# Last dense slot of the second layer: even-expert sum accumulated in place in the output tile

A Trainium2 kernel in raw Bass, reviewed for correctness before it was run.

## The reference

~~~python
import numpy as np
import jax
import jax.numpy as jnp
def _softmax(x, axis=-1):
    return jax.nn.softmax(x, axis=axis)
def _gelu(x):
    return jax.nn.gelu(x, approximate=True)
def _silu(x):
    return jax.nn.silu(x)
def _sigmoid(x):
    return jax.nn.sigmoid(x)
def _layernorm(x, axis=-1, eps=1e-05):
    m = jnp.mean(x, axis=axis, keepdims=True)
    v = jnp.var(x, axis=axis, keepdims=True)
    return (x - m) / jnp.sqrt(v + eps)
def _scatter_add(tgt, idx, src, axis=0):
    return tgt.at[idx].add(src)
def _segment_sum(src, seg, n):
    return jax.ops.segment_sum(src, seg, n)
kernel_name = 'mk_xattn_ffn_d1_seqx_r4_441925'
def setup_inputs(seed: int=0):
    np.random.seed(seed)
    _w = jnp.asarray
    def _rec_inputs():
        import jax
        import jax.numpy as jnp
        _rk = jax.random.key(seed)
        x = 7.22e-05 + 1 * jax.random.normal(jax.random.fold_in(_rk, 1), (2, 1024, 256), jnp.float32)
        _lenS = 1024 - jax.random.randint(jax.random.fold_in(_rk, 7), (2,), 0, max(1, 1024 // 4) + 1, jnp.int32)
        _lenS2 = 64 - jax.random.randint(jax.random.fold_in(_rk, 8), (2,), 0, max(1, 64 // 4) + 1, jnp.int32)
        _ctx_1024P = jax.random.normal(jax.random.fold_in(_rk, 11), (2, 16, 256), jnp.float32)
        _ctx_1024c = jax.random.dirichlet(jax.random.fold_in(_rk, 511), 0.3 * jnp.ones((16,), jnp.float32), (2, 64))
        _ctx_1024t = jnp.einsum('bsk,bkd->bsd', _ctx_1024c, _ctx_1024P)
        _ctx_1024t = _ctx_1024t * jax.lax.rsqrt(jnp.mean(jnp.square(_ctx_1024t)) + 1e-12) * 0.953939
        ctx_1024 = 4.13588e-05 + 0.999923 * (_ctx_1024t + 0.3 * jax.random.normal(jax.random.fold_in(_rk, 611), (2, 64, 256), jnp.float32))
        _validS = jnp.arange(1024)[None, :] < _lenS[:, None]
        _validS2 = jnp.arange(64)[None, :] < _lenS2[:, None]
        _causal = jnp.tril(jnp.ones((1024, 1024), dtype=bool))
        mask_BxSxS2_ik1 = jnp.where(jnp.broadcast_to(_validS2[:, None, :], (2, 1024, 64)), 1, 0).astype(jnp.int32)
        return (x, ctx_1024, mask_BxSxS2_ik1)
    x, ctx_1024, mask_BxSxS2_ik1 = _rec_inputs()
    def _L0_xattn_setup():
        import jax, jax.numpy as jnp
        import numpy as np
        N_HEADS = 16
        D_MODEL = 256
        D_K = D_MODEL // N_HEADS
        B, S = (4, 512)
        NEG_INF = -1000000000.0
        def _proj(x, W, b):
            y = jnp.einsum('bsd,ed->bse', x, W) + b
            Bx, Sx, _ = y.shape
            return y.reshape(Bx, Sx, N_HEADS, D_K).transpose(0, 2, 1, 3)
        key = jax.random.key(seed)
        ks = jax.random.split(key, 12)
        scale = 1.0 / np.sqrt(D_MODEL)
        inp = {'query': jax.random.normal(ks[0], (B, S, D_MODEL), jnp.float32), 'key': jax.random.normal(ks[1], (B, S, D_MODEL), jnp.float32), 'value': jax.random.normal(ks[2], (B, S, D_MODEL), jnp.float32), 'mask': jax.random.randint(ks[3], (B, S, S), 0, 2, jnp.int32), 'Wq': jax.random.normal(ks[4], (D_MODEL, D_MODEL), jnp.float32) * scale, 'bq': jnp.zeros((D_MODEL,), jnp.float32), 'Wk': jax.random.normal(ks[5], (D_MODEL, D_MODEL), jnp.float32) * scale, 'bk': jnp.zeros((D_MODEL,), jnp.float32), 'Wv': jax.random.normal(ks[6], (D_MODEL, D_MODEL), jnp.float32) * scale, 'bv': jnp.zeros((D_MODEL,), jnp.float32), 'Wo': jax.random.normal(ks[7], (D_MODEL, D_MODEL), jnp.float32) * scale, 'bo': jnp.zeros((D_MODEL,), jnp.float32)}
        return inp
    _L0_xattn_all = _L0_xattn_setup()
    _L0_xattn_in = {k: v for k, v in _L0_xattn_all.items() if k in ('Wq', 'bq', 'Wk', 'bk', 'Wv', 'bv', 'Wo', 'bo')}
    del _L0_xattn_all
    def _L0_ffn_setup():
        import jax, jax.numpy as jnp
        import numpy as np
        TAU = 1.0
        K_ROUTE = 3
        EPS = 1e-08
        def _route_combine_weights(x_addr, U, k, tau):
            z = x_addr @ U.T
            topv, topi = jax.lax.top_k(z, k)
            w = jax.nn.softmax(topv / (tau + EPS), axis=1)
            N, L = z.shape
            rows = jnp.arange(N)[:, None]
            return jnp.zeros((N, L), z.dtype).at[rows, topi].add(w)
        def _mixture(inp, C, W):
            L = W.shape[0]
            y = jnp.zeros((inp.shape[0], W.shape[1]), inp.dtype)
            for e in range(L):
                y = y + C[:, e:e + 1] * (inp @ W[e].T)
            return y
        key = jax.random.key(seed)
        ks = jax.random.split(key, 8)
        B, T, D_in, H, D_out, L, d_addr = (8, 2048, 256, 256, 256, 12, 64)
        def unit_rows(k, L_, d_):
            U = jax.random.normal(k, (L_, d_), dtype=jnp.float32)
            U = U - U.mean(axis=1, keepdims=True)
            return U / (jnp.linalg.norm(U, axis=1, keepdims=True) + EPS)
        def norm_tape(k, shape):
            W = jax.random.normal(k, shape, dtype=jnp.float32)
            n = jnp.sqrt(jnp.sum(W * W, axis=tuple(range(1, W.ndim)), keepdims=True)) + 1e-12
            return W / n
        x = jax.random.normal(ks[0], (B, T, D_in), dtype=jnp.float32)
        P_w = jax.random.normal(ks[1], (d_addr, D_in), dtype=jnp.float32) / np.sqrt(D_in)
        U1 = unit_rows(ks[2], L, d_addr)
        U2 = unit_rows(ks[3], L, d_addr)
        U3 = unit_rows(ks[4], L, d_addr)
        W1 = norm_tape(ks[5], (L, H, D_in))
        W2 = norm_tape(ks[6], (L, D_out, H))
        b2 = norm_tape(ks[7], (L, D_out))
        return {'x': x, 'P_w': P_w, 'U1': U1, 'U2': U2, 'U3': U3, 'W1': W1, 'W2': W2, 'b2': b2}
    _L0_ffn_all = _L0_ffn_setup()
    _L0_ffn_in = {k: v for k, v in _L0_ffn_all.items() if k in ('P_w', 'U1', 'U2', 'U3', 'W1', 'W2', 'b2')}
    del _L0_ffn_all
    return {'x': x, 'ctx_1024': ctx_1024, 'mask_BxSxS2_ik1': mask_BxSxS2_ik1, 'L0_xattn_Wq': _L0_xattn_in['Wq'], 'L0_xattn_bq': _L0_xattn_in['bq'], 'L0_xattn_Wk': _L0_xattn_in['Wk'], 'L0_xattn_bk': _L0_xattn_in['bk'], 'L0_xattn_Wv': _L0_xattn_in['Wv'], 'L0_xattn_bv': _L0_xattn_in['bv'], 'L0_xattn_Wo': _L0_xattn_in['Wo'], 'L0_xattn_bo': _L0_xattn_in['bo'], 'L0_ffn_P_w': _L0_ffn_in['P_w'], 'L0_ffn_U1': _L0_ffn_in['U1'], 'L0_ffn_U2': _L0_ffn_in['U2'], 'L0_ffn_U3': _L0_ffn_in['U3'], 'L0_ffn_W1': _L0_ffn_in['W1'], 'L0_ffn_W2': _L0_ffn_in['W2'], 'L0_ffn_b2': _L0_ffn_in['b2']}
def reference(x, ctx_1024, mask_BxSxS2_ik1, L0_xattn_Wq, L0_xattn_bq, L0_xattn_Wk, L0_xattn_bk, L0_xattn_Wv, L0_xattn_bv, L0_xattn_Wo, L0_xattn_bo, L0_ffn_P_w, L0_ffn_U1, L0_ffn_U2, L0_ffn_U3, L0_ffn_W1, L0_ffn_W2, L0_ffn_b2):
    import jax
    import jax.numpy as jnp
    def _L0_xattn_ref(query, key, value, mask, Wq, bq, Wk, bk, Wv, bv, Wo, bo):
        import jax, jax.numpy as jnp
        import numpy as np
        N_HEADS = 16
        D_MODEL = 256
        D_K = D_MODEL // N_HEADS
        B, S = (4, 512)
        NEG_INF = -1000000000.0
        def _proj(x, W, b):
            y = jnp.einsum('bsd,ed->bse', x, W) + b
            Bx, Sx, _ = y.shape
            return y.reshape(Bx, Sx, N_HEADS, D_K).transpose(0, 2, 1, 3)
        q = _proj(query, Wq, bq)
        k = _proj(key, Wk, bk)
        v = _proj(value, Wv, bv)
        scores = jnp.einsum('bhqd,bhkd->bhqk', q, k) / jnp.sqrt(jnp.float32(D_K))
        m = mask[:, None, :, :]
        scores = jnp.where(m == 0, jnp.float32(NEG_INF), scores)
        p_attn = jax.nn.softmax(scores, axis=-1)
        x = jnp.einsum('bhqk,bhkd->bhqd', p_attn, v)
        x = x.transpose(0, 2, 1, 3).reshape(query.shape[0], -1, D_MODEL)
        return jnp.einsum('bsd,ed->bse', x, Wo) + bo
    def _L0_ffn_ref(x, P_w, U1, U2, U3, W1, W2, b2):
        import jax, jax.numpy as jnp
        import numpy as np
        TAU = 1.0
        K_ROUTE = 3
        EPS = 1e-08
        def _route_combine_weights(x_addr, U, k, tau):
            z = x_addr @ U.T
            topv, topi = jax.lax.top_k(z, k)
            w = jax.nn.softmax(topv / (tau + EPS), axis=1)
            N, L = z.shape
            rows = jnp.arange(N)[:, None]
            return jnp.zeros((N, L), z.dtype).at[rows, topi].add(w)
        def _mixture(inp, C, W):
            L = W.shape[0]
            y = jnp.zeros((inp.shape[0], W.shape[1]), inp.dtype)
            for e in range(L):
                y = y + C[:, e:e + 1] * (inp @ W[e].T)
            return y
        B, T, D = x.shape
        xf = x.reshape(B * T, D)
        xa = xf @ P_w.T
        C1 = _route_combine_weights(xa, U1, K_ROUTE, TAU)
        C2 = _route_combine_weights(xa, U2, K_ROUTE, TAU)
        C3 = _route_combine_weights(xa, U3, K_ROUTE, TAU)
        h = jax.nn.gelu(_mixture(xf, C1, W1), approximate=False)
        y = _mixture(h, C2, W2) + C3 @ b2
        return y.reshape(B, T, -1)
    x = x + _L0_xattn_ref(_layernorm(x, axis=-1), ctx_1024, ctx_1024, mask_BxSxS2_ik1, L0_xattn_Wq, L0_xattn_bq, L0_xattn_Wk, L0_xattn_bk, L0_xattn_Wv, L0_xattn_bv, L0_xattn_Wo, L0_xattn_bo)
    x = x + _L0_ffn_ref(_layernorm(x, axis=-1), L0_ffn_P_w, L0_ffn_U1, L0_ffn_U2, L0_ffn_U3, L0_ffn_W1, L0_ffn_W2, L0_ffn_b2)
    return x
_drawn_inputs = setup_inputs
def setup_inputs(seed=0):
    import zlib
    import numpy as np
    out = dict(_drawn_inputs(seed))
    spreads = {'L0_xattn_bq': (0.0, 0.364),
     'L0_xattn_bk': (0.0, 0.8),
     'L0_xattn_bv': (0.0, 0.1),
     'L0_xattn_bo': (0.0, 0.1)}
    factors = {'L0_ffn_U1': 8.0, 'L0_ffn_U2': 8.0, 'L0_ffn_W1': 8.0, 'L0_ffn_W2': 8.0}
    for name, (base, spread) in spreads.items():
        noise = np.random.default_rng([zlib.crc32(name.encode()), seed]).standard_normal(out[name].shape)
        drawn = base * np.exp(spread * noise) if base else spread * noise
        out[name] = jnp.asarray(drawn.astype(out[name].dtype))
    for name, factor in factors.items():
        out[name] = (out[name] * factor).astype(out[name].dtype)
    return out
~~~

## The kernel before

This version passed the check below.

Parts that the change does not touch are left out, as marked.

~~~python
from contextlib import ExitStack
import concourse.bass as bass
from concourse import mybir
ALU = mybir.AluOpType
ACT = mybir.ActivationFunctionType
AX_X = mybir.AxisListType.X
F32 = mybir.dt.float32
F32R = mybir.dt.float32r
BF16 = mybir.dt.bfloat16
I32 = mybir.dt.int32
U32 = mybir.dt.uint32
P = 128
MASKED = -2.0 ** 99
LN_EPS = 1e-5
TOP_K = 3
def xattn_ffn_kernel(nc: bass.Bass, x, mask, ctx_t, wq_t, bq, wk_t, bk, wv_t, bv, wo_t, bo,
                     p_w, u_t, w1_t, w2_t, b2, out):
    BATCH, SEQ, D = x.shape
    KEYS = mask.shape[2]
    HEADS = 16
    DK = D // HEADS
    C = D // P
    TPB = SEQ // P
    T = BATCH * TPB
    EXPERTS = w1_t.shape[1]
    PAIRS = EXPERTS // 2
    ROUTES = 3 * EXPERTS
    HPC = P // DK
    HP = HEADS // 2
    VW = DK + 1
    CHUNKS = 2 * PAIRS
    RING = 3
    SCALE = float(DK) ** -0.5
    HPG = HPC // 2
    HALF = P // 2
    KBD = 7
    V_SET = KBD + 2 * BATCH
    SETUP = V_SET + 2
    ROW = 32
    SUMS = EXPERTS + 1
    BANK = (0, 1, 2, 3, 4, 6)
    assert 2 * KEYS == P and C == 2 and EXPERTS % 2 == 0
    S1, S = 8, 12
    AT, GATE, ROW_W = D, D + 1, D + 16
    REGION = (S + 1) * P
    ZERO_ROW = EXPERTS * REGION
    LISTED = (S1, S)
    BLOCKS = tuple((n * P * TOP_K + EXPERTS * (P - 1)) // P for n in LISTED)
    FIRST = (0, BLOCKS[0], BLOCKS[0] + BLOCKS[1])
    NOWHERE = 1 << 20
    assert (REGION // P) * EXPERTS <= 256
    LOADS, OUTS, HT, Y_BANK = 8, 8, 3, (3, 4, 6)
    BATCH_REGS, MORE_REGS = 24, 8
    PE_TAILS = (2, 6, 10)
    POOL_TAILS = tuple(t for t in range(S) if t not in PE_TAILS)
    TABLE = 15
    XS = 2
    HS, SUM_LOADS, TAIL_LOADS = 4, 4, 8
    EARLY = 8
    SLOTS = tuple((0, t) for t in range(S1, T)) + tuple((1, t) for t in range(S, T))
    DENSE = T - S1
    EARLY_SLOTS, MID = 2, 9
    EARLY_BANK = (7, 0, 1)
    TAIL_BANK = (5, 7)
    SENT = (8, 9, 10, 0, 1, 11, 2, 3, 4, 5, 6, 7)
    C3_AT = (10, 12, 14, 16, 19, 21, 23, 25, 28, 30, 32, 34, 37, 39, 41, 43)
    C3_SPLIT = (8, 17, 26, 35)
    ROUTE = ((0, 4), (4, 4), (S1, EARLY_SLOTS))
    FOUND, INDEXED, LESSENED, PLACED, SUMMED, WEIGHED, CHOSEN, STEPS = 1, 2, 3, 4, 5, 7, 8, 9
    DENSE_AT, BIAS_AT = S, S + len(SLOTS) - EARLY_SLOTS
    LATE_TOPS = BIAS_AT + T
    LATE_LESS, LATE_SUMMED, LATE_WEIGHED = 1, 2, 4
    RANKS_OF = (2, 3)
    with ExitStack() as ctx:
        def sb(name, shape, dt=F32):
            return ctx.enter_context(nc.sbuf_tensor(name, shape, dt))
        def sem(name):
            return ctx.enter_context(nc.semaphore(name))
# ... lines 79 to 101 left out
        with nc.sbuf_tensor("xd_0", [P, 2, 4, C, P], F32R) as xd_0:
# ... lines 103 to 110 left out
        with nc.sbuf_tensor("late_rows", [P, 2 * half_keys], F32) as late_rows:
            pass
        with nc.sbuf_tensor("xd_1", [P, 2, 2, C, P], F32R) as xd_1:
            pass
        kbd_hh = sb("kbd_hh", [P, BATCH, C, 2, HPG, KEYS], F32R)
        with nc.sbuf_tensor("xd_2", [P, 2, 2, C, P], F32R) as xd_2:
# ... lines 117 to 123 left out
        with nc.sbuf_tensor("below_xs_0", [P, EARLY, C, 2 * D], F32), \
                nc.sbuf_tensor("xs_0", [P, XS, TOP_K, ROW_W], F32) as xs_0:
            pass
        with nc.sbuf_tensor("below_xs_2", [P, EARLY + 2, C, 2 * D], F32), \
                nc.sbuf_tensor("xs_2", [P, XS, TOP_K, ROW_W], F32) as xs_2:
            pass
        w_h = sb("w_h", [P, CHUNKS, C, 2 * D], F32R)
        with nc.sbuf_tensor("below_xs_1", [P, EARLY, C, 2 * D], F32), \
                nc.sbuf_tensor("xs_1", [P, XS, TOP_K, ROW_W], F32) as xs_1:
            pass
        with nc.sbuf_tensor("below_xs_3", [P, EARLY + 2, C, 2 * D], F32), \
                nc.sbuf_tensor("xs_3", [P, XS, TOP_K, ROW_W], F32) as xs_3:
# ... lines 136 to 143 left out
        with nc.sbuf_tensor("bt", [P, 2, HT, C, P], F32R) as bt:
            pass
        with nc.sbuf_tensor("mid", [P, 2 * TOP_K * D], F32) as mid:
# ... lines 147 to 184 left out
        list_rows = [nc.dram_tensor(f"list_rows{i}", (ZERO_ROW + P, ROW_W), F32) for i in range(2)]
        y_token = [nc.dram_tensor(f"y_token{i}", (LISTED[i] * P * TOP_K, D), F32) for i in range(2)]
# ... lines 187 to 193 left out
        base += T * EXPERTS
        c_d = per_tile[:, base:base + len(SLOTS) * EXPERTS].bitcast(F32).rearrange("p (s e) -> p s e", s=len(SLOTS))
        base += len(SLOTS) * EXPERTS
        row_at = []
        for n in LISTED:
# ... lines 199 to 202 left out
        def xs(t):
            return xs_parts[t // XS][:, t % XS, :, :]
        stage_f = stage[:, :, :, :].rearrange("p r c n -> p (r c n)")
        prob_f, prob_tf, s_df = flat(prob), flat(prob_t), flat(s_d)
# ... lines 207 to 220 left out
        tail_in = [wide(stage_f, i) for i in range(4)] + sum_in
        assert len(block_in) == LOADS and len(y_out) == OUTS
        assert len(tail_in) == TAIL_LOADS and len(sum_in) == SUM_LOADS and len(hs_rows) == HS
        xd_h, xd_l = ([w[:, part, i, :, :] for w, n in ((xd_0, 4), (xd_1, 2), (xd_2, 2)) for i in range(n)]
                      for part in range(2))
# ... lines 226 to 229 left out
        w2_l, w1_l = (w_l[:, a:b, :, :].rearrange("p n c o -> p (n c o)") for a, b in ((PAIRS, CHUNKS), (0, PAIRS)))
        consts = flat(wv_sb)
        region_of, marks, w_step = (consts[:, i * 16:i * 16 + EXPERTS] for i in range(3))
        lane, lane_row = consts[:, 48:49], consts[:, 49:50]
        row_end, row_count, blocks_of, block_end, region_left, ended = (
            consts[:, 64 + i * 16:64 + i * 16 + EXPERTS] for i in range(6))
        ended_left, ended_w = (consts[:, 160 + i * 16:160 + i * 16 + EXPERTS] for i in range(2))
        left = consts[:, 192:193]
        table_cols = consts[:, 256:256 + 3 * ROW]
        square = flat(wk_sb)[:, 0:EXPERTS * EXPERTS].rearrange("p (a b) -> p a b", a=EXPERTS)
        up_to = flat(wk_sb)[:, 160:160 + EXPERTS * EXPERTS].rearrange("p (a b) -> p a b", a=EXPERTS)
        int_row = bv_sb[:, :].bitcast(I32)
        end_row = [int_row[0:1, i * 16:i * 16 + EXPERTS] for i in range(2)]
        table_rows = [int_row[0:2, 32 + i * 64:32 + i * 64 + BLOCKS[i]] for i in range(2)]
        sum1 = [w[:, :, :].rearrange("p c t -> p (c t)") for w in xf_t]
        sum2 = [xn[:, :], xn_t[:, :, :].rearrange("p c t -> p (c t)")]
        h_in = a_n
        h = xf[:, :]
        banks = ctx.enter_context(nc.psum_tensor("banks", [P, 8, 512], F32))
        ps_s = banks[:, 0:2, :].rearrange("p b (h k) -> p (b h) k", k=KEYS)
        ps_pt = banks[:, 2:4, :].rearrange("p b n -> p (b n)").rearrange("p (j t) -> p j t", t=P)
        ps_v = banks[:, 4, 0:HP * 2 * VW]
        ps_x = halves(banks[:, 5, 0:D])
        ps_a = halves(banks[:, 6, 0:D])
        ps_o = banks[:, 6, 0:D]
        ps_q = halves(banks[:, 7, 0:D])
        ps_g = banks[:, 6, 0:C * ROUTES].rearrange("p (c r) -> p c r", c=C)
        def bank_of(slot, pair):
            return EARLY_BANK[(slot * PAIRS + pair) % len(EARLY_BANK)] if slot < EARLY_SLOTS else BANK[pair]
        def sums_of(slot):
            return sum1 if EARLY_SLOTS <= slot < DENSE else sum2
        ps_t = ps_x
        ps_yb = banks[:, 5, 0:D]
        LAST_Z = T - 3
        ps_z = [banks[:, 4, 384:384 + ROUTES], banks[:, 7, D + P:D + P + ROUTES]]
        ps_rank = [banks[:, b, at:at + n * EXPERTS].rearrange("p (t e) -> p t e", t=n)
                   for b, at, n in ((4, 448, 4), (7, 128, S))]
        ps_end = [banks[:, b, 448:448 + EXPERTS] for b in (4, 7)]
        ps_table = [banks[0:3 * ROW, b, 0:P] for b in (4, 7)]
        ps_c3 = banks[0:3 * ROW, 7, 0:P]
        def place_high_keys(engine, b, signal):
            engine.tensor_tensor(kbd_hh[:, b, :, :, :, :].rearrange("p c g h k -> p (c g) h k"),
                                 kt_hh[:, :, :, b * KEYS:(b + 1) * KEYS].rearrange("p c g k -> p (c g) k").unsqueeze(2)
                                 .to_broadcast([P, 2 * C, HPG, KEYS]),
                                 head_in[:, :].unsqueeze(1).unsqueeze(3).to_broadcast([P, 2 * C, HPG, KEYS]),
                                 ALU.mult).then_inc(signal, 1)
        def place_low_keys(engine, b, signal):
            engine.tensor_tensor(kbd_l[:, b, :, :, :],
                                 kt_l[:, :, b * KEYS:(b + 1) * KEYS].unsqueeze(2).to_broadcast([P, C, HPC, KEYS]),
                                 head_of[:, :].unsqueeze(1).unsqueeze(3).to_broadcast([P, C, HPC, KEYS]),
                                 ALU.mult).then_inc(signal, 1)
        def mask_keys(engine, b, signal):
            engine.wait_ge(mask_in[b], 16)
            engine.tensor_scalar(mask_bias[:, b * TPB:(b + 1) * TPB, :], mask_all[:, b * TPB:(b + 1) * TPB, :],
                                 0, MASKED, ALU.is_equal, ALU.mult).then_inc(signal, 1)
        x_in = [sem(f"x_in{i}") for i in range(4)]
        k_in, q_in, v_in, o_in, ffn_in = (sem(n) for n in ("k_in", "q_in", "v_in", "o_in", "ffn_in"))
        mask_in = [sem(f"mask_in{b}") for b in range(BATCH)]
        ctx_in, bq_in = sem("ctx_in"), sem("bq_in")
        w_in = [sem(f"w_in{r}") for r in range(RING)]
        bv_in, bo_in = sem("bv_in"), sem("bo_in")
# ... lines 291 to 340 left out
        c3t_done, c3t_copied = sem("c3t_done"), sem("c3t_copied")
        y_done, y_added = sem("y_done"), sem("y_added")
        pair_done, acc = sem("pair_done"), sem("acc")
        h_ready, ht_done = sem("h_ready"), sem("ht_done")
        h_hi, h_lo = sem("h_hi"), sem("h_lo")
# ... lines 346 to 352 left out
        def rings(first, last, i, ring):
            return len([n for n in range(first, last) if n % ring == i])
        def tail_count(t):
            return 16 * (rings(0, FIRST[2], t % TAIL_LOADS, LOADS) + t // TAIL_LOADS + 1)
        block = ctx.enter_context(nc.Block())
        @block.sync
        def _(sp):
            sp.dma_start(wk_sb[:, :, :], rows(wk_t)).then_inc(k_in, 16)
            sp.dma_start(x_all[:, 0:1, :], x_dram[0][:, 0:1, :]).then_inc(x_in[0], 16)
            sp.dma_start(wq_sb[:, :, :], rows(wq_t)).then_inc(q_in, 16)
            sp.dma_start(x_all[:, 1:2, :], x_dram[0][:, 1:2, :]).then_inc(x_in[1], 16)
            sp.dma_start(mask_all[:, 0:TPB, :], mask_dram[0]).then_inc(mask_in[0], 16)
            sp.dma_start(wv_sb[:, :, :], rows(wv_t)).then_inc(v_in, 16)
            sp.dma_start(bv_sb[:, :], bv.partition_broadcast(P)).then_inc(bv_in, 16)
            sp.dma_start(bo_sb[:, :], bo.partition_broadcast(P)).then_inc(bo_in, 16)
            sp.dma_start(x_all[:, 2:TPB, :], x_dram[0][:, 2:TPB, :]).then_inc(x_in[2], 16)
            sp.dma_start(wo_sb[:, :, :], rows(wo_t)).then_inc(o_in, 16)
            sp.dma_start(pw_sb[:, :], p_w).then_inc(ffn_in, 16)
# ... lines 371 to 373 left out
            sp.dma_start(mask_all[:, TPB:T, :], mask_dram[1]).then_inc(mask_in[1], 16)
            sp.dma_start(x_all[:, TPB:T, :], x_dram[1]).then_inc(x_in[3], 16)
            def load_weights(n):
                layer, pair = n // PAIRS, n % PAIRS
# ... lines 378 to 444 left out
            def store(t):
                sp.dma_start(out_dram[:, t // TPB, t % TPB, :], x_all[:, t, :]).then_inc(stored, 16)
            all_sent(1)
            for t in range(S + TAIL_LOADS):
# ... lines 449 to 455 left out
            for slot in range(DENSE, len(SLOTS)):
                sp.wait_ge(acc, SUMS * slot + SUMS)
                sp.wait_ge(y_added, T)
                store(SLOTS[slot][1])
            sp.wait_ge(stored, 16 * T)
        @block.gpsimd
        def _(pool):
# ... lines 463 to 490 left out
            def inverse_deviation2(t):
# ... lines 492 to 498 left out
                pool.tensor_scalar(shift2[:, :], mean_var2[:, 0:1], rstd2[:, 0:1], -1.0,
                                   ALU.mult, ALU.mult).then_inc(shift2_ready, 1)
            def add_output_bias(t):
                pool.wait_ge(xn_ready, t + 1)
                pool.tensor_tensor(x_all[:, t, :], x_all[:, t, :], bo_sb[:, :], ALU.add).then_inc(xb_ready, 1)
            def split_weights(n):
                pool.wait_ge(w_hi, n + 1)
# ... lines 506 to 645 left out
        def _(act):
# ... lines 647 to 687 left out
            def normalise2(t):
# ... lines 689 to 691 left out
                if t < S1:
                    nc.scalar.activation(xs(t)[:, :, 0:D], x_all[:, t:t + 1, :].to_broadcast([P, TOP_K, D]),
                                         ACT.Identity, bias=shift2[:, 0:1], scale=rstd2[:, 0:1]).then_inc(xf_ready, 1)
                else:
                    nc.scalar.activation(xf[:, :], x_all[:, t, :], ACT.Identity, bias=shift2[:, 0:1],
                                         scale=rstd2[:, 0:1]).then_inc(xf_ready, 1)
            def copy_xf(t):
                act.wait_ge(xft_done, t + 1)
                if t > 1:
                    act.wait_ge(z_done, t - 1)
                nc.scalar.activation(xf_t[t % 2][:, :, :], ps_t, ACT.Copy).then_inc(xf_copied, 1)
                if t >= S1:
                    if t == S1:
                        act.wait_ge(kbd_set, 3)
                        act.wait_ge(v_done, BATCH)
                    if t == S1 + 4:
                        act.wait_ge(s_done, S1)
                    nc.scalar.activation(xd_h[t - S1], ps_t, ACT.Copy).then_inc(xd_hi, 1)
            def copy_z(t):
                act.wait_ge(z_done, t + 1)
                if t == 0:
                    act.wait_ge(mask_set, 1)
                    act.wait_ge(setup_dve, KBD)
                nc.scalar.activation(z_all[:, t, :], ps_z[t // LAST_Z], ACT.Copy).then_inc(z_copied, 1)
            def first_pair(slot):
                layer, t = SLOTS[slot]
                sums = sums_of(slot)
                if slot > 0:
                    act.wait_ge(acc, SUMS * slot)
                else:
                    act.wait_ge(q_done, T)
                act.wait_ge(pair_done, PAIRS * slot + 1)
                if slot < EARLY_SLOTS:
                    act.wait_ge(route, STEPS * len(ROUTE))
                else:
                    act.wait_ge(dense_placed, 4)
                for e in range(2):
                    nc.scalar.activation(sums[e], banks[:, bank_of(slot, 0), e * D:(e + 1) * D], ACT.Copy,
                                         scale=c_d[:, slot, e:e + 1]).then_inc(acc, 1)
            def exponentials(n):
                act.wait_ge(route, STEPS * n + LESSENED)
                count = ROUTE[n][1]
                nc.scalar.activation(top_e[:, 0:count, :], top_d[:, 0:count, :], ACT.Exp).then_inc(e_ready, 1)
            act.wait_ge(consts_set, 6)
            nc.scalar.activation(ident_b[:, :], ident[:, :], ACT.Copy).then_inc(ident_b_set, 1)
            copy_xt(0)
            act.wait_ge(setup_dve, 3)
            for half in range(2):
                nc.scalar.activation(kt_hh[half * HALF:(half + 1) * HALF, :, 0, :].bitcast(F32R),
                                     kt[0:HALF, :, :], ACT.Copy).then_inc(kt_hh_set, 1)
            act.wait_ge(bq_in, 16)
            q_high(0)
            copy_xt(1)
            q_high(1)
            exp_scores(0)
            copy_xt(2)
            act.wait_ge(o_in, 16)
            nc.scalar.activation(wo_h[:, :, :], wo_sb[:, :, :], ACT.Copy).then_inc(wo_hi, 1)
            act.wait_ge(ffn_in, 80)
            act.wait_ge(consts_set, 10)
            for i in range(3):
                r = slice(i * ROW, i * ROW + EXPERTS)
                nc.scalar.activation(b2_hhl[r, :], b2_sb[r, :], ACT.Copy).then_inc(b2_hi, 1)
            copy_pt(0)
            q_high(2)
            exp_scores(1)
            copy_xt(3)
# ... lines 759 to 816 left out
            def gelu(t):
                slot = t - S1
                act.wait_ge(acc, SUMS * slot + SUMS)
                if t > S:
                    act.wait_ge(ht_done, t - S)
# ... lines 822 to 825 left out
            def gelu_rows(t):
# ... lines 827 to 835 left out
                else:
                    act.wait_ge(acc, SUMS * (t - S1) + SUMS)
                    src = h_early[t - S1] if t - S1 < EARLY_SLOTS else h_in[:, :]
                hs = hs_rows[n % HS]
# ... lines 840 to 911 left out
        def _(dve):
            def statistics(t, parts, dst, done, ready, waited):
                dve.bn_stats(parts[:, :], x_all[:, t, :]).then_inc(done, 1)
                dve.wait_ge(done, t + 1)
                dve.memset(waited[:, :], 0.0)
# ... lines 917 to 924 left out
            def normalise1(t):
# ... lines 926 to 928 left out
                dve.tensor_scalar(xn[:, :], x_all[:, t, :], mean_var[:, 0:1], rstd[:, 0:1],
                                  ALU.subtract, ALU.mult).then_inc(xn_ready, 1)
            def q_low(t):
                dve.wait_ge(q_hi, 2 * t + 2)
# ... lines 933 to 949 left out
            def divide_by_sum(t):
# ... lines 951 to 956 left out
                dve.tensor_tensor(a_n[:, :].rearrange("p (h v) -> p h v", v=DK), pv[:, :, 0:DK],
                                  r_sum[:, :].unsqueeze(2).to_broadcast([P, HEADS, DK]),
                                  ALU.mult).then_inc(a_ready, 1)
            def a_low(t):
                dve.wait_ge(a_hi, t + 1)
# ... lines 962 to 964 left out
            def add_attention(t):
                dve.wait_ge(o_done, t + 1)
                dve.wait_ge(xb_ready, t + 1)
                dve.tensor_tensor(x_all[:, t, :], ps_o, x_all[:, t, :], ALU.add).then_inc(x2_ready, 1)
            def find_top(n):
                first, count = ROUTE[n]
# ... lines 971 to 992 left out
            def weigh_top(n):
# ... lines 994 to 1000 left out
                if first < S1:
                    for i in range(0, count, XS):
                        ins = dve.tensor_tensor(xs_parts[(first + i) // XS][:, :, :, GATE], e[:, i:i + XS, :],
                                                e_rec[:, i:i + XS].unsqueeze(2).to_broadcast([P, XS, TOP_K]), ALU.mult)
                    ins.then_inc(route, 1)
                else:
                    dve.tensor_tensor(top_d[:, 0:count, :], e, e_rec[:, 0:count].unsqueeze(2)
                                      .to_broadcast([P, count, TOP_K]), ALU.mult).then_inc(route, 1)
            def choose(i, count, signal, at):
                dve.wait_ge(signal, at)
# ... lines 1011 to 1019 left out
            def rows_of(i, first, count, l, signal, at):
                dve.wait_ge(rank_done, i + 1)
                dve.tensor_tensor(at_rank[:, 0:count, :, :], at_e[:, 0:count, :, :],
                                  ps_rank[l][:, 0:count, :].unsqueeze(3).to_broadcast([P, count, EXPERTS, TOP_K]),
                                  ALU.mult).then_inc(rank_used, 1)
                dve.wait_ge(signal, at)
                with nc.allow_low_precision(reason="whole numbers up to 256"):
# ... lines 1027 to 1040 left out
            def early_spread(n):
# ... lines 1042 to 1045 left out
                dve.tensor_tensor(at_rank[:, 0:count, :, :], at_e[:, 0:count, :, :],
                                  top_d[:, 0:count, :].unsqueeze(2).to_broadcast([P, count, EXPERTS, TOP_K]),
                                  ALU.mult).then_inc(route, 1)
                dve.wait_ge(route, STEPS * n + CHOSEN)
                dve.tensor_reduce(c_d[:, first - S1:first - S1 + count, :], at_rank[:, 0:count, :, :], AX_X,
                                  ALU.add).then_inc(route, 1)
            def xd_low(t):
# ... lines 1053 to 1066 left out
            def table_counts(i):
# ... lines 1068 to 1074 left out
                dve.tensor_tensor(square, up_to, blocks_of.unsqueeze(1).to_broadcast([P, EXPERTS, EXPERTS]),
                                  ALU.mult).then_inc(table, 1)
                dve.tensor_scalar(region_left, blocks_of, float(-P), float(REGION), ALU.mult,
                                  ALU.add).then_inc(table, 1)
                dve.wait_ge(table, at + 6)
                dve.tensor_reduce(block_end, square, AX_X, ALU.add).then_inc(table, 1)
            def table_places(i):
# ... lines 1082 to 1084 left out
                dve.wait_ge(table, at + 9)
                dve.tensor_tensor(ended_left, ended, region_left, ALU.mult).then_inc(table, 1)
                dve.tensor_tensor(ended_w, ended, w_step, ALU.mult).then_inc(table, 1)
                dve.wait_ge(table, at + 10)
                dve.tensor_reduce(left, ended_left, AX_X, ALU.add).then_inc(table, 1)
# ... lines 1090 to 1096 left out
                dve.wait_ge(table_t, i + 1)
                dve.tensor_copy(table_rows[i], ps_table[i][0:2, 0:BLOCKS[i]]).then_inc(table, 1)
            def split_low(n):
                dve.wait_ge(w_hi, n + 1)
                dve.tensor_tensor(w_l[:, n, :, :], stage[:, n % RING, :, :], w_h[:, n, :, :].bitcast(F32),
                                  ALU.subtract).then_inc(w_split_late, 1)
            def sum_pair(slot, pair):
                layer, t = SLOTS[slot]
                sums = sums_of(slot)
                dve.wait_ge(pair_done, PAIRS * slot + pair + 1)
                for e in (2 * pair, 2 * pair + 1):
                    product = banks[:, bank_of(slot, pair), (e % 2) * D:(e % 2 + 1) * D]
                    dve.wait_ge(acc, SUMS * slot + (2 if pair == 1 else e - 1))
                    dve.scalar_tensor_tensor(out=sums[e % 2], in0=product, scalar=c_d[:, slot, e:e + 1],
                                             in1=sums[e % 2], op0=ALU.mult, op1=ALU.add).then_inc(acc, 1)
            def last_sum(slot):
                layer, t = SLOTS[slot]
                if slot < EARLY_SLOTS:
                    dve.wait_ge(pv_done, T)
                    dve.wait_ge(acc, SUMS * slot + EXPERTS)
                    dve.tensor_tensor(h_early[slot], sum2[0], sum2[1], ALU.add).then_inc(acc, 1)
                elif layer == 0:
                    if slot == EARLY_SLOTS:
                        dve.wait_ge(at_done, T)
                    elif t <= S:
                        dve.wait_ge(hs_ready, SENT.index(t - 1) + 1)
                    if t > S:
                        dve.wait_ge(h_ready, t - S)
                    dve.wait_ge(acc, SUMS * slot + EXPERTS)
                    dve.tensor_tensor(h_in[:, :], sum1[0], sum1[1], ALU.add).then_inc(acc, 1)
                else:
                    dve.wait_ge(acc, SUMS * slot + EXPERTS - 1)
                    dve.tensor_tensor(x_all[:, t, :], x_all[:, t, :], sum2[0], ALU.add).then_inc(d_half, 1)
                    dve.wait_ge(acc, SUMS * slot + EXPERTS)
                    dve.wait_ge(d_half, t - S + 1)
                    dve.tensor_tensor(x_all[:, t, :], x_all[:, t, :], sum2[1], ALU.add).then_inc(acc, 1)
            def sum_pairs(slot, pairs):
                for pair in pairs:
                    sum_pair(slot, pair)
                    if pair == PAIRS - 1:
                        last_sum(slot)
            dve.wait_ge(x_in[0], 16)
            stats1(0)
            normalise1(0)
            dve.wait_ge(ctx_in, 32)
            dve.tensor_copy(ctx_dup[:, :, :, :, :],
                            ctx_sb[:, :, :].rearrange("p c (b k) -> p (c b) k", b=BATCH).unsqueeze(2)
                            .to_broadcast([P, C * BATCH, 2, KEYS])).then_inc(setup_dve, 1)
            dve.wait_ge(x_in[1], 16)
            stats1(1)
            dve.wait_ge(kt_done, C)
            for c in range(C):
                dve.tensor_scalar(kt[:, c, :], banks[:, 0, c * P:(c + 1) * P], bk_sb[:, c:c + 1], SCALE,
                                  ALU.add, ALU.mult).then_inc(setup_dve, 1)
            dve.wait_ge(setup_dve, 3)
            dve.tensor_copy(kt_h[:, :, :].bitcast(F32R), kt[:, :, :]).then_inc(setup_dve, 1)
            dve.wait_ge(setup_dve, 4)
            dve.tensor_tensor(kt_l[:, :, :], kt[:, :, :], kt_h[:, :, :], ALU.subtract).then_inc(setup_dve, 1)
            for half in range(2):
                dve.tensor_copy(kt_hh[half * HALF:(half + 1) * HALF, :, 1, :].bitcast(F32R),
                                kt[HALF:P, :, :]).then_inc(kt_hh_set, 1)
            normalise1(1)
            mask_keys(dve, 0, setup_dve)
            dve.wait_ge(consts_set, 9)
            dve.wait_ge(kt_hh_set, 4)
            place_high_keys(dve, 0, setup_dve)
            q_low(0)
# ... lines 1164 to 1275 left out
            def late_lessen():
                dve.wait_ge(late_found, len(finds))
                dve.tensor_tensor(late_w[:, :, :], late_top[:, :, 0:TOP_K],
                                  late_top[:, :, 0:1].to_broadcast([P, LATE_TOPS, TOP_K]), ALU.subtract).then_inc(late, 1)
# ... lines 1280 to 1284 left out
            def late_weights():
                dve.wait_ge(late, LATE_SUMMED + 1)
                dve.tensor_tensor(late_w[:, :, :], late_w[:, :, :],
                                  late_sum[:, 1, :].unsqueeze(2).to_broadcast([P, LATE_TOPS, TOP_K]),
                                  ALU.mult).then_inc(late, 1)
            def late_index(r, first, slot, count, at, signal):
                dve.wait_ge(late_found, found[slot])
# ... lines 1292 to 1302 left out
            def late_spread(dst, src, slot, count, signal, at):
                dve.wait_ge(late, LATE_WEIGHED)
                dve.wait_ge(signal, at)
                dve.tensor_tensor(dst[:, 0:count, :, :], src[:, 0:count, :, :],
                                  late_w[:, slot:slot + count, :].unsqueeze(2).to_broadcast([P, count, EXPERTS, TOP_K]),
                                  ALU.mult).then_inc(signal, 1)
            def rank_route(step):
                i = 2
# ... lines 1311 to 1319 left out
            def dense_route(step):
                if step < 3:
                    r, first, slot, count = finds[3 + step]
                    late_index(r, first, slot, count, slot - DENSE_AT, dense_placed if step == 2 else None)
                n = len(SLOTS) - EARLY_SLOTS
                if step == 3:
                    late_place(at_e, n, dense_placed, 1)
                if step == 4:
                    late_spread(at_rank, at_e, DENSE_AT, n, dense_placed, 2)
                if step == 5:
                    dve.wait_ge(dense_placed, 3)
                    dve.tensor_reduce(c_d[:, EARLY_SLOTS:len(SLOTS), :], at_rank[:, 0:n, :, :], AX_X,
                                      ALU.add).then_inc(dense_placed, 1)
            def bias_route(step):
# ... lines 1334 to 1355 left out
            def add_bias(t):
                dve.wait_ge(y_done, t + 1)
                dve.tensor_tensor(x_all[:, t, :], ps_yb, x_all[:, t, :], ALU.add).then_inc(y_added, 1)
            def sum_tail(t):
                if t in PE_TAILS:
# ... lines 1361 to 1363 left out
                else:
                    dve.wait_ge(y_whole, POOL_TAILS.index(t) + 1)
                    y = quarter(tail_in[t % TAIL_LOADS], 0)
                dve.tensor_tensor(x_all[:, t, :], y, x_all[:, t, :], ALU.add).then_inc(x_summed, 1)
            for j in range(BLOCKS[0]):
                block_low(j)
# ... lines 1370 to 1405 left out
            sum_pairs(6, range(3, 4))
            h_low(13)
            sum_rows(6)
            sum_pairs(6, range(4, PAIRS))
            sum_pairs(7, range(1, 3))
            sum_rows(7)
            sum_pairs(7, range(3, 4))
            h_low(14)
            sum_pairs(7, range(4, PAIRS))
            sum_pairs(8, range(1, 3))
            h_low(15)
            for pair in range(3, PAIRS):
                sum_pair(8, pair)
            block_low(FIRST[1])
            last_sum(8)
            for j in range(BLOCKS[1]):
                if j > 0:
                    block_low(FIRST[1] + j)
                if j < 7:
                    bias_route(j)
                if j - 1 in C3_SPLIT:
                    c3_low(C3_SPLIT.index(j - 1))
                if j - 3 in C3_AT:
                    add_bias(C3_AT.index(j - 3))
            sum_pairs(9, range(1, PAIRS))
            sum_pairs(10, range(1, 3))
            sum_tail(0)
            sum_pairs(10, range(3, 4))
            sum_tail(1)
            sum_pairs(10, range(4, PAIRS))
            sum_tail(2)
            sum_tail(3)
            sum_pairs(11, range(1, 2))
            sum_tail(4)
            sum_pairs(11, range(2, 3))
            sum_tail(5)
            sum_tail(6)
            sum_tail(7)
            sum_pairs(11, range(3, 4))
            sum_tail(8)
            sum_pairs(11, range(4, 5))
            for t in range(9, S):
                sum_tail(t)
            sum_pairs(11, range(5, PAIRS))
        @block.tensor
        def _(pe):
            def split_product(dst, left, right):
                (lh, ll), (rh, rl) = left, right
                terms = [(c, a, b) for c in range(C) for a, b in ((lh, rh), (ll, rh), (lh, rl))]
                for i, (c, a, b) in enumerate(terms):
                    ins = pe.matmul(dst, a(c), b(c), start=(i == 0), stop=(i == len(terms) - 1))
                return ins
            def whole(w):
                return lambda c: w[:, c, :]
            def keys_project(m):
                for c in range(C):
                    ins = pe.matmul(banks[:, 0, m * P:(m + 1) * P], wk_sb[:, c, m * P:(m + 1) * P],
                                    ctx_sb[:, c, :], start=(c == 0), stop=(c == C - 1))
                ins.then_inc(kt_done, 1)
            def values_project(b):
                pe.wait_ge(v_in, 16)
# ... lines 1467 to 1562 left out
            def logits(t):
# ... lines 1564 to 1570 left out
                else:
                    pe.wait_ge(acc, SUMS + 8)
                for c in range(C):
                    ins = pe.matmul(ps_z[t // LAST_Z], xf_t[t % 2][:, c, :], router_w[:, c, :],
# ... lines 1575 to 1606 left out
            def early_pairs(first, last):
                for n in range(first, last):
# ... lines 1609 to 1616 left out
                    if n >= len(EARLY_BANK):
                        o = n - len(EARLY_BANK)
                        pe.wait_ge(acc, SUMS * (o // PAIRS) + 2 * (o % PAIRS) + 2)
                    split_product(banks[:, bank_of(slot, pair), :], [whole(part[slot]) for part in (xd_h, xd_l)],
                                  (lambda c: w_h[:, pair, c, :], lambda c: w_l[:, pair, c, :])).then_inc(pair_done, 1)
            pe.wait_ge(k_in, 16)
            pe.wait_ge(ctx_in, 32)
# ... lines 1624 to 1697 left out
            def transpose_block(i, j):
# ... lines 1699 to 1703 left out
                if g < 2:
                    pe.wait_ge(acc, SUMS + 2 * (4 + g) + 2)
                if i == 1 and j < HT:
                    pe.wait_ge(acc, SUMS * (MID - 1) + 2 * (g % HT) + 2)
                if g >= HT:
                    pe.wait_ge(block_lo, g - HT + 1)
# ... lines 1710 to 1713 left out
            def multiply_block(i, j):
# ... lines 1715 to 1723 left out
                if i == 1 and j < HT:
                    pe.wait_ge(acc, SUMS * (MID - 1) + 2 * (HT + g % HT) + 2)
                if g >= HT:
                    pe.wait_ge(block_out, g - HT + 1)
# ... lines 1728 to 1730 left out
            def expert_pairs(slot, pairs):
                layer, t = SLOTS[slot]
                left = [whole(part[t - S1]) for part in (xd_h, xd_l)]
                for pair in pairs:
# ... lines 1735 to 1741 left out
                    else:
                        pe.wait_ge(acc, SUMS * slot - SUMS + 2 * pair + 2)
                    n = layer * PAIRS + pair
                    split_product(banks[:, BANK[pair], :], left,
                                  (lambda c: w_h[:, n, c, :], lambda c: w_l[:, n, c, :])).then_inc(pair_done, 1)
            def transpose_h(t):
                pe.wait_ge(h_ready, t - S + 1)
# ... lines 1749 to 1762 left out
            def expert_bias(t):
                pe.wait_ge(c3t_copied, t + 1)
                if t > 0:
                    pe.wait_ge(y_added, t)
                else:
                    pe.wait_ge(h_lo, T - S)
                pe.matmul(ps_yb, c3_t[:, :], b2_hhl[:, :], start=True, stop=True).then_inc(y_done, 1)
            def add_rows(n):
                t = PE_TAILS[n]
                pe.wait_ge(rows_here[t % TAIL_LOADS], tail_count(t))
                if n == 0:
                    pe.wait_ge(y_added, T)
                if n == 1:
                    pe.wait_ge(c3t_copied, T)
# ... lines 1777 to 1842 left out
_INS = ["x", "mask", "ctx_t", "wq_t", "bq", "wk_t", "bk", "wv_t", "bv", "wo_t", "bo", "p_w", "u_t", "w1_t", "w2_t", "b2"]
_OUTS = [((2, 1024, 256), "float32")]
def kernel(x, ctx_1024, mask_BxSxS2_ik1, L0_xattn_Wq, L0_xattn_bq, L0_xattn_Wk, L0_xattn_bk, L0_xattn_Wv,
# ... lines 1846 to 1867 left out
    for name in _INS:
        a = _np.ascontiguousarray(laid_out[name])
        arrays[f"in_{name}_dram"] = a
        args.append(nc.dram_tensor(f"in_{name}_dram", a.shape, _mybir.dt.from_np(a.dtype), kind="ExternalInput").ap())
    for i, (shape, dtype) in enumerate(_OUTS):
        dt = _mybir.dt.from_np(_np.dtype(dtype))
        args.append(nc.dram_tensor(f"out_{i}_dram", shape, dt, kind="ExternalOutput").ap())
# ... lines 1875 to 1878 left out
~~~

## The change

For the last dense slot (layer 1, tile 15), the even experts' running sum is kept directly in `x_all[:, 15, :]` instead of `sum2[0]`. This removes one full-tile add from the end of the kernel's critical path. VectorE starts that sum itself in `first_into_x()`, folding expert 0's product into the residual as soon as slot 10 is finished. ScalarE then evacuates only expert 1 into `sum2[1]`, so the two starting products are taken in parallel and the last step is a single add.

~~~diff
--- before.py
+++ after.py
@@ -256,8 +256,10 @@
         ps_g = banks[:, 6, 0:C * ROUTES].rearrange("p (c r) -> p c r", c=C)
         def bank_of(slot, pair):
             return EARLY_BANK[(slot * PAIRS + pair) % len(EARLY_BANK)] if slot < EARLY_SLOTS else BANK[pair]
         def sums_of(slot):
+            if slot == len(SLOTS) - 1:
+                return x_all[:, SLOTS[slot][1], :], sum2[1]
             return sum1 if EARLY_SLOTS <= slot < DENSE else sum2
         ps_t = ps_x
         ps_yb = banks[:, 5, 0:D]
         LAST_Z = T - 3
@@ -724,9 +726,9 @@
                 if slot < EARLY_SLOTS:
                     act.wait_ge(route, STEPS * len(ROUTE))
                 else:
                     act.wait_ge(dense_placed, 4)
-                for e in range(2):
+                for e in ((1,) if slot == len(SLOTS) - 1 else (0, 1)):
                     nc.scalar.activation(sums[e], banks[:, bank_of(slot, 0), e * D:(e + 1) * D], ACT.Copy,
                                          scale=c_d[:, slot, e:e + 1]).then_inc(acc, 1)
             def exponentials(n):
                 act.wait_ge(route, STEPS * n + LESSENED)
@@ -1123,14 +1125,24 @@
                     if t > S:
                         dve.wait_ge(h_ready, t - S)
                     dve.wait_ge(acc, SUMS * slot + EXPERTS)
                     dve.tensor_tensor(h_in[:, :], sum1[0], sum1[1], ALU.add).then_inc(acc, 1)
+                elif slot == len(SLOTS) - 1:
+                    dve.wait_ge(acc, SUMS * slot + EXPERTS)
+                    dve.tensor_tensor(x_all[:, t, :], x_all[:, t, :], sum2[1], ALU.add).then_inc(acc, 1)
                 else:
                     dve.wait_ge(acc, SUMS * slot + EXPERTS - 1)
                     dve.tensor_tensor(x_all[:, t, :], x_all[:, t, :], sum2[0], ALU.add).then_inc(d_half, 1)
                     dve.wait_ge(acc, SUMS * slot + EXPERTS)
                     dve.wait_ge(d_half, t - S + 1)
                     dve.tensor_tensor(x_all[:, t, :], x_all[:, t, :], sum2[1], ALU.add).then_inc(acc, 1)
+            def first_into_x():
+                slot = len(SLOTS) - 1
+                x_t = x_all[:, SLOTS[slot][1], :]
+                dve.wait_ge(pair_done, PAIRS * slot + 1)
+                dve.wait_ge(y_added, T)
+                dve.scalar_tensor_tensor(out=x_t, in0=banks[:, bank_of(slot, 0), 0:D], scalar=c_d[:, slot, 0:1],
+                                         in1=x_t, op0=ALU.mult, op1=ALU.add).then_inc(acc, 1)
             def sum_pairs(slot, pairs):
                 for pair in pairs:
                     sum_pair(slot, pair)
                     if pair == PAIRS - 1:
@@ -1432,8 +1444,9 @@
             sum_tail(0)
             sum_pairs(10, range(3, 4))
             sum_tail(1)
             sum_pairs(10, range(4, PAIRS))
+            first_into_x()
             sum_tail(2)
             sum_tail(3)
             sum_pairs(11, range(1, 2))
             sum_tail(4)
~~~

## The check

The check is the build for the chip, then a run in the instruction-level simulator with its race detector on. The run must end, and the outputs must be finite and agree with the reference within bounds. The ways it can end:

A. it passes
B. a data race: two accesses to the same memory (SBUF, PSUM or DRAM) that nothing orders, a PSUM bank conflict among them
C. a semaphore race: a wait that different increments can meet, or an increment or clear that is not ordered with a wait and can change what the wait sees
D. deadlock or hang: instructions wait on each other for ever, whether the build finds the cycle, the simulator stops, or the run times out
E. NaN or inf turns up in an output or on the way
F. wrong values: finite, but they differ from the reference by more than the check allows
G. a read of memory that was never written or still holds another tile's data, or an access out of bounds
H. the build refuses the kernel: no space, an operand or instruction that the hardware rules do not allow, or a check of the builder such as low-precision accumulation
I. the chip stops the program with an error

## The review, before the run

Constants: T = 16, PAIRS = 6, SUMS = 13, `len(SLOTS)` = 12. The slot concerned is 11, tile 15, and its pair 0 lies in `BANK[0]`, bank 0.

**PSUM bank 0 (least trusted).** Previously ScalarE took both halves of pair 0, and VectorE read only pairs 1 to 5, which are in other banks. Now two engines read bank 0.
- ScalarE reads `banks[:, 0, 256:512]` in `first_pair(11)`, after `acc >= 143` and `pair_done >= 67`.
- VectorE reads `banks[:, 0, 0:256]` in `first_into_x()`, after `pair_done >= 67` and `y_added >= 16`.

Neither waits for the other. The first point where they join is `sum_pair(11, 1)` at `acc >= 145`, after both reads. The timing makes overlap likely: 143 is reached when `last_sum(10)` completes, and `first_into_x()` is the next VectorE instruction. `pair_done` 67 can come early, since PE needs only `acc >= 132` to write that bank.

The columns are disjoint and both accesses are reads, so no bytes conflict. The Trainium skill's PSUM page, however, says two engines on one bank and quadrant collide even when both only read, including ScalarE against VectorE on disjoint columns. Both operands cover all 128 partitions. No visible line closes this. The doubt is whether the detector reports read against read.

**`acc` counts.** Slot 11 still yields 13 increments: one from `first_into_x`, one from ScalarE, ten from pairs 1 to 5, and one from `last_sum`. The increments to 144 and 145 now come from two engines in either order, but nothing shown waits for 144. Both experts of pair 1 wait for 145. Expert 4 waits for 146, expert 11 for 153, `last_sum` for 155 and the store for 156. `first_into_x` has no `acc` wait, but it follows `last_sum(10)` on the same queue, so it cannot stand in for an increment up to 143. `kt_hh_set` already mixes increments from two engines under a wait for the total.

**`x_all[:, 15, :]`.** `add_bias(15)` runs at j = 46, the last trip, since `BLOCKS[1]` is 47. `dve.wait_ge(y_added, T)` orders its write before the new read. Experts 2, 4, 6, 8 and 10 then read and write the tile in place, each behind an `acc` wait covering the previous even expert. The store waits for 156. Safe.

**`sum2[1]`.** ScalarE overwrites it only after `acc >= 143`, which includes slot 10's final read. `sum2[0]` is no longer used in slot 11. Safe.

**`c_d`.** VectorE wrote slot 11's weights in `dense_route`. Earlier slots' `acc` waits carry ScalarE's `dense_placed >= 4`. Safe.

**`d_half`.** Slots 8, 9 and 10 bring it to 3, and slot 10 waits for 3. Slot 11 neither increments nor waits. Safe in the code shown.

**Deadlock.** VectorE now waits for slot 11's pair 0 before `sum_tail(2)`. This could close a cycle only if PE placed a tail product needing `sum_tail(2)`'s result before that pair. The tail order on PE is not shown. `add_rows(0)` and `add_rows(1)` show no such wait, so the risk is small.

**Operands and numerics.** The new instruction has one PSUM input, one SBUF input and a `[P, 1]` scalar, the same form as `sum_pair`. Only the order of fp32 additions changes.

The whole risk rests on bank 0. The kernel otherwise appears to give an engine a whole bank at a time: single 256-column tails and block outputs each get their own bank, and the high and low reads are chained by data.

A 0.35, B 0.54, C 0.03, D 0.04, E 0.005, F 0.015, G 0.005, H 0.01, I 0.005

Forecast: B

## The result

The version failed with a data race.

~~~text
PsumBankConflict: PSUM bank conflict (core 0): DVE READ(banks) and the earlier Activation READ(banks) both use PSUM bank 0, partitions 0-31, and nothing orders them: the earlier instruction is Activation instruction #497 and engine DVE is only synchronized with Activation instructions through #496. Two engines may not access one 2048-byte PSUM bank within the same 32-partition quadrant at the same time, reads included and whether or not their bytes overlap (here partitions 0-127 on Activation and 0-127 on DVE): the bank is one single-ported RAM per partition and the hardware does not arbitrate. On trn2 the NEFF runs to completion and NRT reports TRAINIUM_NC_ERROR_TYPE_PSUM_COLLISION (NRT_EXEC_COMPLETED_WITH_ERR, code 1004), a colliding read can return corrupted data and a colliding Activation or DVE write is mostly dropped; measured for every pairing of a PE write, an Activation read or write and a DVE read or write in one block, clean across quadrants and across banks. Order the two with a semaphore wait, or put them on different banks. (neuron-cc's scheduler fences such pairs, in a pass concourse does not run; Tile serializes the accesses to each PSUM bank.)
Prior Instruction I-3296 : ACT Activation wait:S[dense_placed]>=4 out=[dt.float32@xn_t_set:[[256, 128], [1, 256]]] in=[dt.float32@banks_set+256:[[4096, 128], [1, 256]], 0, dt.float32@mask_all_set+901:[[1024, 128], [1, 1]], 0] func=ActivationFunctionType.Copy  update:S[acc]++1
Current Instruction I-4798 : DVE TensorScalarPtr wait:S[y_added]>=16 out=[dt.float32@x_all_set+3840:[[4096, 128], [1, 256]]] in=[dt.float32@banks_set:[[4096, 128], [1, 256]], dt.float32@mask_all_set+900:[[1024, 128], [1, 1]], dt.float32@x_all_set+3840:[[4096, 128], [1, 256]]] op0=AluOpType.mult reverse0=False op1=AluOpType.add reverse1=False apply_transpose=False is_tensor_scalar_addr=False is_scalar_tensor_tensor=True is_tensor_tensor_scan=False negate_second_output=False  update:S[acc]++1
~~~

## The repair

A later version passed the same check. Against the failing version:

~~~diff
--- before.py
+++ after.py
@@ -712,19 +712,21 @@
             def copy_z(t):
                 act.wait_ge(z_done, t + 1)
                 if t == 0:
                     act.wait_ge(mask_set, 1)
                     act.wait_ge(setup_dve, KBD)
                 nc.scalar.activation(z_all[:, t, :], ps_z[t // LAST_Z], ACT.Copy).then_inc(z_copied, 1)
             def first_pair(slot):
                 layer, t = SLOTS[slot]
                 sums = sums_of(slot)
-                if slot > 0:
+                if slot == len(SLOTS) - 1:
+                    act.wait_ge(acc, SUMS * slot + 1)
+                elif slot > 0:
                     act.wait_ge(acc, SUMS * slot)
                 else:
                     act.wait_ge(q_done, T)
                 act.wait_ge(pair_done, PAIRS * slot + 1)
                 if slot < EARLY_SLOTS:
                     act.wait_ge(route, STEPS * len(ROUTE))
                 else:
                     act.wait_ge(dense_placed, 4)
                 for e in ((1,) if slot == len(SLOTS) - 1 else (0, 1)):
~~~

## Why

**The fault.** Before the change, `first_pair(slot)` on ScalarE read both halves of pair 0's bank, and in slot 11 VectorE took only pairs 1 to 5, from other banks. The change splits the last slot's pair 0 between two engines. `for e in ((1,) if slot == len(SLOTS) - 1 else (0, 1)):` leaves expert 1 to ScalarE. `first_into_x()` gives expert 0 to VectorE through `in0=banks[:, bank_of(slot, 0), 0:D]`.

For slot 11, `bank_of(11, 0)` is `BANK[0]`, which is bank 0. ScalarE reads columns 256 to 511 of it and VectorE columns 0 to 255, each on all 128 partitions.

The waits with SUMS = 13 and PAIRS = 6 are these:
- ScalarE waits for `acc` at 143, `pair_done` at 67 and `dense_placed` at 4.
- VectorE waits for `pair_done` at 67 and `y_added` at 16.

None of these waits is met by the other engine's read of bank 0. `y_added` is raised by VectorE itself, earlier on its own queue. The 143rd `acc` comes from `last_sum(10)`, and `first_into_x()` is the next VectorE work after it. If `pair_done` is already at 67, both engines are released by the end of slot 10. If it is not, the same PE increment releases both. The first ordering comes later, when `sum_pair(11, 1)` waits for `acc` at 145.

The tool's message has this shape. The Activation instruction reads `banks_set+256` and writes `xn_t_set`, which is `sum2[1]`. The DVE instruction reads `banks_set` and writes `x_all_set+3840`. Since 3840 is 15 × 256, that is tile 15, the tile of slot 11. DVE is known to be past Activation instruction #496, and the read is #497. The bytes are disjoint and both accesses are reads. The report is about the shared bank.

**The repair.** One wait changes. For the last slot ScalarE now uses `act.wait_ge(acc, SUMS * slot + 1)`, which is 144. `elif slot > 0:` keeps the old wait for slots 1 to 10.

Only `first_into_x()` can raise `acc` from 143 to 144. ScalarE's own increment lies behind the wait, and every `sum_pair` of slot 11 waits for at least 145. The increment is attached to the VectorE instruction that reads the bank, so at 144 that read has finished. ScalarE then reads, raises `acc` to 145 and releases pair 1.

This is a cure and not a silenced check: a semaphore now orders the two reads. The price is that the two starting products are no longer taken in parallel. The repaired version passed, so the new wait closes no cycle either.

**What the repair leaves alone.** The repair keeps the `sums_of` branch, the new `last_sum` branch without `d_half`, the in-place sum in `x_all`, the position of `first_into_x()` and the loop that skips expert 0. They pass once the reads are ordered.

**Not settled.** The message proves that order was missing. It does not show whether the two reads overlapped in time, nor by how much. No output of the failing version is shown.

## On a chip

It could do harm on a chip whenever the two reads overlap, which is possible because the same events can release both. The Trainium skill's PSUM page reports that ScalarE and VectorE reads of one bank and quadrant at the same time, disjoint columns included, raise `PSUM_COLLISION`, end the run with status 1004 and mostly return wrong data. That this kernel's two reads would meet in time on a chip was not run.

## The review in hindsight

The review forecast B and named the place. The deciding step was to list the waits of the two readers of bank 0 and find that "Neither waits for the other. The first point where they join is `sum_pair(11, 1)` at `acc >= 145`". It did not stop at the disjoint columns or at both accesses being reads, and carried the case on to the bank rule.

Its one real weakness is the remaining doubt, "whether the detector reports read against read", which left 0.35 on a pass. The rule it had just cited covers reads against reads and disjoint columns, and its own wait list had already shown that nothing orders the two. An unordered pair under that rule had been established, and the check lists a PSUM bank conflict under B, so the evidence supported a firmer forecast.

The other suspicions it closed or rated small, among them the `acc` totals, `c_d`, `d_half`, `sum2[1]`, the in-place tile and the deadlock, did not show in the repaired version, which keeps that code apart from ScalarE's wait and passes.

## What to carry to other kernels

When work on one PSUM bank is split between ScalarE and VectorE, list every access by bank and 32-partition quadrant, not by column, and count reads against reads. Two engines that wait for the same producer are not ordered with each other by that: look for a wait on one that only the other's instruction can meet, directly or through a third engine. If there is none, chain the two through a semaphore increment attached to the first access and a wait for it before the second, or put the halves in different banks, as the Trainium skill's PSUM page advises.
